# A change to a kernel

A Trainium2 kernel in raw Bass. Each change is traced through the code before it is run; then its result is given, and at the end why.

## The kernel

This version passes the check below. Parts that the changes do not touch are left out, as marked.

~~~python
import math
import concourse.bass as bass
from concourse import mybir
from contextlib import ExitStack
FP32 = mybir.dt.float32
BF16 = mybir.dt.bfloat16
I32 = mybir.dt.int32
ALU = mybir.AluOpType
ACT = mybir.ActivationFunctionType
AX = mybir.AxisListType
P = 128
class Signal:
    def __init__(self, sem, per_layer, before=0):
        self.sem, self.per_layer, self.before = sem, per_layer, before
    def at(self, layer, k):
        return layer * self.per_layer + (self.before + k)
class Chain:
    def __init__(self, eng, sem):
        self.eng, self.sem, self.n = eng, sem, 0
    def step(self, ins):
        ins.then_inc(self.sem, 1)
        self.n += 1
    def wait(self):
        self.eng.wait_ge(self.sem, self.n)
    def restart(self):
        if self.n:
            self.wait()
            self.eng.sem_clear(self.sem)
            self.n = 0
def slot_plan(n_nodes, n_edges, n_tiles):
    mean = (n_edges - n_nodes) / n_nodes
    tail, law, beyond = 1.0, math.exp(-mean), []
    for k in range(4 * int(mean) + 64):
        tail -= law
        beyond.append(n_nodes * max(tail, 0.0))
        law *= mean / (k + 1)
    plan = []
    for t in range(n_tiles):
        most = 0.05 if t == 0 else P * t
        plan.append(next(k for k, b in enumerate(beyond) if b <= most))
    return [max(k, 8) for k in plan[::-1]]
def build(nc, x, src, dst, w_p, b_p, w_q, w_h, w_u, w_mix, v_cols, out):
    N, D = x.shape
    L = w_mix.shape[0]
    E = src.shape[0]
    T = -(-N // P)
    NP = T * P
    LAST = N - (T - 1) * P
    PADS = NP - N
    EP, EC = 125, E // 125
    HC = 25
    HCH = EC // HC
    PLAN = slot_plan(N, E, T)
    KW = PLAN[T - 1]
    STRIDE = 8
    WL = KW + STRIDE
    NW = -(-(E // STRIDE + 1) // 16) * 16
    RW = D + KW + 4
    NODE, DEG, ARCS, START = (KW + i for i in range(4))
    BATCHES = [(0, 7), (7, 13), (13, 19), (19, T)]
    SP_LEN = STRIDE * (NW - 1) + WL
    BINS = 64
    BB = BINS // 4
    GW = 4
    GROUPS = []
    for t in range(T):
        full, rest = divmod(PLAN[t], GW)
        k0 = 0
        for j, nk in enumerate([GW] + [rest] * (rest > 0) + [GW] * (full - 1)):
            GROUPS.append((t, j, k0, nk))
            k0 += nk
    NG = len(GROUPS)
    R = 16
    W = 2 * D + 1
    slot_before, slot_total = [], [0] * R
    for n, (_, _, _, nk) in enumerate(GROUPS):
        slot_total[n % R] += 16 * nk
        slot_before.append(slot_total[n % R])
    tile_groups = [[n for n, g in enumerate(GROUPS) if g[0] == t] for t in range(T)]
    END = {tile_groups[t][-1]: t for t in range(T)}
    CH = [(c, min(4, T - c)) for c in range(0, T, 4)]
    NC = len(CH)
    INV_N = 1.0 / N
    BN_EPS, LN_EPS, STD_EPS, SLOPE, DELTA = 1e-5, 1e-5, 1e-30, 0.01, 4.0
    ctx = ExitStack()
    with ctx:
        def sb(name, shape, dt=FP32):
            return ctx.enter_context(nc.sbuf_tensor(name, shape, dt))
        def sem(name):
            return ctx.enter_context(nc.semaphore(name))
        src_pad = nc.dram_tensor("src_pad", [SP_LEN], I32).ap()
        windows = nc.dram_tensor("windows", [NW, WL], I32).ap()
        rank_dram = nc.dram_tensor("rows_by_rank", [NP, RW], FP32).ap()
        p0_table = nc.dram_tensor("p_by_node", [NP, W], FP32).ap()
        p_table = nc.dram_tensor("p_by_rank", [NP, 2 * D], FP32).ap()
        ident = sb("ident", [P, P])
        ones_d = sb("ones_d", [P, P])
        centre = sb("centre", [P, P])
        node_no = sb("node_no", [P, T], I32)
        plan_sb = sb("plan_sb", [P, T])
# ... lines 101 to 106 left out
        small = sb("small", [P, 6, T])
        key_b = sb("key_b", [P, T], BF16)
        real = sb("real", [P, T])
        rank_i = sb("rank_i", [P, T], I32)
# ... lines 111 to 116 left out
        index = sb("index", [P, T, KW + 4], I32)
# ... lines 118 to 126 left out
        uT = sb("uT", [P, NP])
# ... lines 128 to 130 left out
        G = sb("G", [P, R, GW, W])
        G_flat = G[:, :, :, :].rearrange("p r k f -> p (r k f)")
        def carver(flat, size):
            taken = [0]
            def carve(n):
                at = taken[0]
                taken[0] += n
                assert taken[0] <= size
                return flat[:, at:at + n]
            return carve
# ... lines 141 to 158 left out
        p_nat = carve(T * W).rearrange("p (t f) -> p t f", f=W)
        rows_flat = carve(T * RW)
        rows = rows_flat.rearrange("p (t f) -> p t f", f=RW)
# ... lines 162 to 188 left out
        ex_rank = sb("ex_rank", [P, 1], I32)
        acc = sb("acc", [P, 2, GW, D])
        msq = sb("msq", [P, 2, D])
        var = sb("var", [P, 2, D])
        agg = sb("agg", [P, 2, 4 * D])
        aggT = sb("aggT", [P, 2, 4 * D])
        u_sb = sb("u_sb", [P, 2, D])
        bstats = sb("bstats", [P, T, 6])
        mv = sb("mv", [P, 8])
        fstats = sb("fstats", [P, 4, 6])
        fmv = sb("fmv", [P, 2, 4, 2])
        fsd = sb("fsd", [P, 2, 4])
        ps = ctx.enter_context(nc.psum_tensor("ps", [P, 8, 512], FP32))
        s_const = sem("constants_set")
        s_dst = sem("dst_loaded")
        s_srcp = sem("src_padded")
        s_win = sem("windows_laid")
        s_digits = sem("digit_hots")
        s_hist = sem("digit_hots_used")
        s_cnt = sem("degrees_counted")
        s_deg = sem("degrees_copied")
        s_pre = sem("degree_prefixes")
        s_bins = sem("bin_hots")
        s_places = sem("bin_places")
        s_info = sem("ranks_known")
        s_xpad = sem("x_pad_zeroed")
        s_xn = sem("x_loaded")
        s_row = sem("window_rows_known")
        s_wing = [sem(f"windows_gathered{b}") for b in range(len(BATCHES))]
        s_ready = sem("rows_ready")
        s_rowd = sem("rows_scattered")
# ... lines 220 to 251 left out
        dve_used = Signal(sem("groups_compared"), NG)
        rank_kept = Signal(sem("ranks_kept"), NG)
# ... lines 254 to 296 left out
        def rows_out(c):
            return 16 * sum(CH[i][1] for i in range(c % 2, c + 1, 2))
        block = ctx.enter_context(nc.Block())
        def hot(t):
            return slice(t * P, (t + 1) * P)
        def cols(c):
            t0, nt = CH[c]
            return slice(t0 * P, (t0 + nt) * P)
        def over_bins(ap):
            return ap.rearrange("p (q f) -> p q f", q=4)
        @block.sync
        def _(sp):
# ... lines 309 to 316 left out
            sp.dma_start(windows, bass.AP(tensor=src_pad.tensor, offset=0,
                                          ap=[[STRIDE, NW], [1, WL]])).then_inc(s_win, 16)
            sp.wait_ge(s_xpad, 1)
            sp.dma_start(rows[:, 0:T - 1, 0:D],
                         x[0:(T - 1) * P, :].rearrange("(t p) d -> p t d", p=P)).then_inc(s_xn, 16)
            sp.dma_start(rows[0:LAST, T - 1, 0:D], x[(T - 1) * P:N, :]).then_inc(s_xn, 16)
            sp.wait_ge(s_info, 1)
            for c, (t0, nt) in enumerate(CH):
                sp.wait_ge(s_p0, c + 1)
                sp.dma_start(p0_table[t0 * P:(t0 + nt) * P, :].rearrange("(t p) f -> p t f", p=P),
                             p_nat[:, t0:t0 + nt, :]).then_inc(s_pstored, 16)
            sp.wait_ge(s_rowd, 16 * T)
            sp.dma_start(index[:, :, :], rank_dram[:, D:RW].bitcast(I32).rearrange("(t p) f -> p t f", p=P))\
                .then_inc(s_infor, 16)
            sp.dma_start(x_r[:, :, :], rank_dram[:, 0:D].rearrange("(t p) d -> p t d", p=P)).then_inc(s_xr, 16)
            def of_layer(w, l):
                return w[l]
            def update_weights(l):
                sp.dma_start(w_u_sb[:, :, :], of_layer(w_u, l)).then_inc(s_wu, 16)
                sp.dma_start(w_q_sb[:, :], of_layer(w_q, l)).then_inc(s_wu, 16)
                sp.dma_start(w_h_sb[:, :], of_layer(w_h, l)).then_inc(s_wu, 16)
            def mix_weights(l):
                sp.dma_start(w_mix_sb[:, :], of_layer(w_mix, l)).then_inc(s_wa, 16)
                sp.dma_start(v_sb[:, :], of_layer(v_cols, l)).then_inc(s_wa, 16)
            update_weights(0)
            mix_weights(0)
            for l in range(L - 1):
# ... lines 344 to 347 left out
                update_weights(l + 1)
                for c, (t0, nt) in enumerate(CH):
                    sp.wait_ge(p_copied.sem, p_copied.at(l, c + 1))
                    sp.dma_start(p_table[t0 * P:(t0 + nt) * P, :].rearrange("(t p) f -> p t f", p=P),
# ... lines 352 to 356 left out
        def _(pool):
            g = nc.gpsimd
            g.memset(zeros_i[:, :], 0).then_inc(s_const, 1)
            g.memset(rows[:, T - 1, 0:D], 0.0).then_inc(s_xpad, 1)
            g.iota(digits[:, :, :], [[1, P], [0, HC]], base=0, channel_multiplier=0,
                   allow_small_or_imprecise_dtypes=True).then_inc(s_const, 1)
            g.memset(ones_b[:, :], 1.0)
            g.memset(ones_f[:, :], 1.0)
            g.memset(ones_d[:, :], 1.0 / D)
            g.memset(ident[:, :], 0.0)
            g.memset(centre[:, :], -1.0 / D)
            g.memset(eps_ln[:, :], LN_EPS)
            g.memset(eps_std[:, :], STD_EPS)
            g.memset(two_c[:, :], 2.0)
            for t in range(T):
                g.memset(plan_sb[:, t:t + 1], float(PLAN[t]))
            g.iota(slot_no[:, :, :], [[0, T], [1, KW]], base=0, channel_multiplier=0,
                   allow_small_or_imprecise_dtypes=True)
            g.iota(node_no[:, :], [[P, T]], base=0, channel_multiplier=1).then_inc(s_const, 1)
            pool.wait_ge(s_const, 3)
            g.affine_select(out=ident[:, :], in_=ident[:, :], compare_op=ALU.not_equal, fill=1.0,
                            base=0, pattern=[[-1, P]], channel_multiplier=1)
            g.affine_select(out=centre[:, :], in_=centre[:, :], compare_op=ALU.not_equal, fill=1.0 - 1.0 / D,
                            base=0, pattern=[[-1, P]], channel_multiplier=1)
            g.affine_select(out=before_f[:, :], in_=ones_f[:, :], compare_op=ALU.is_gt, fill=0.0,
                            base=0, pattern=[[1, P]], channel_multiplier=-1)
            g.affine_select(out=before_b[:, :], in_=ones_b[:, :], compare_op=ALU.is_gt, fill=0.0,
                            base=0, pattern=[[1, P]], channel_multiplier=-1).then_inc(s_const, 1)
            pool.wait_ge(s_win, 16)
            pool.wait_ge(s_row, 1)
            for b, (t0, t1) in enumerate(BATCHES):
                for t in range(t0, t1):
                    g.indirect_dma_start(win_i[:, t, :], None, windows,
                                         bass.IndirectOffsetOnAxis(ap=row_i[:, t:t + 1], axis=0),
                                         bounds_check=NW - 1, oob_is_err=False).then_inc(s_wing[b], 16)
            pool.wait_ge(s_info, 1)
            pool.wait_ge(s_xn, 32)
            for b, (t0, t1) in enumerate(BATCHES):
                pool.wait_ge(s_ready, b + 1)
                pool.sem_inc(s_turn, 1)
# ... lines 397 to 400 left out
            def extras(l):
                with pool.If(pool.value_load(extra_i[0:1, T:T + 1], min_val=0, max_val=T * E) > 0):
                    with pool.Fori(0, T) as t:
                        more = pool.value_load(extra_i[0:1, bass.ds(t, 1)], min_val=0, max_val=T * E)
                        with pool.If(more > 0):
                            with pool.Fori(0, more):
                                pool.wait_ge(x_arc, 1)
                                pool.sem_clear(x_arc)
                                g.indirect_dma_start(ex_src[:, :], None,
                                                     src_pad.rearrange("(e a) -> e a", a=1),
                                                     bass.IndirectOffsetOnAxis(ap=ex_arc[:, :], axis=0))\
                                    .then_inc(x_src, 16)
                                pool.wait_ge(x_node, 1)
                                pool.sem_clear(x_node)
                                g.indirect_dma_start(ex_row[:, :], None, p0_table,
                                                     bass.IndirectOffsetOnAxis(ap=ex_node[:, :], axis=0))\
                                    .then_inc(x_p, 16)
                                if l:
                                    pool.wait_ge(x_rank, 1)
                                    pool.sem_clear(x_rank)
                                    g.indirect_dma_start(ex_row[:, 0:2 * D], None, p_table,
                                                         bass.IndirectOffsetOnAxis(ap=ex_rank[:, :], axis=0))\
                                        .then_inc(x_q, 16)
                        pool.nop()
                    pool.nop()
                pool.nop()
            def gather(l):
                for n, (t, _, k0, nk) in enumerate(GROUPS):
                    if n == R:
                        if l == 0:
                            pool.wait_ge(s_extra, 1)
                            pool.sem_inc(s_turn, 1)
                        extras(l)
                    if n >= R:
                        pool.wait_ge(dve_used.sem, dve_used.at(l, n - R + 1))
                        pool.wait_ge(pe_used.sem, pe_used.at(l, n - R + 1))
                        if l == 0:
                            pool.wait_ge(rank_kept.sem, rank_kept.at(l, n - R + 1))
                    for j in range(nk):
                        table, w = (p_table, 2 * D) if l else (p0_table, W)
                        g.indirect_dma_start(G[:, n % R, j, 0:w], None, table,
                                             bass.IndirectOffsetOnAxis(ap=index[:, t, k0 + j:k0 + j + 1], axis=0))\
                            .then_inc(gathered[n % R].sem, 16)
            pool.wait_ge(s_infor, 16)
            pool.wait_ge(s_pstored, 16 * NC)
            for l in range(L):
                if l:
                    pool.wait_ge(p_stored.sem, p_stored.at(l - 1, 16 * NC))
                gather(l)
            for t in range(T):
                pool.wait_ge(f_done, t + 1)
                g.indirect_dma_start(out, bass.IndirectOffsetOnAxis(ap=index[:, t, NODE:NODE + 1], axis=0),
                                     o_sb[:, (t // 4) % 2, (t % 4) * D:(t % 4 + 1) * D], None,
                                     bounds_check=N - 1, oob_is_err=False).then_inc(f_out[(t // 4) % 2], 16)
            for c in (NC - 2, NC - 1):
                pool.wait_ge(f_out[c % 2], rows_out(c))
        @block.tensor
        def _(pe):
            mm = nc.tensor.matmul
            cnt = ps[:, 0, 0:T]
            def count(b, first, last):
                for c in range(HC):
                    ins = mm(cnt, hot_lo[:, b, :, c], hot_hi[:, b, :, c],
                             start=first and c == 0, stop=last and c == HC - 1)
                return ins
            pe.wait_ge(s_digits, 1)
            count(0, True, False).then_inc(s_hist, 1)
# ... lines 468 to 478 left out
            mm(ps[:, 1, 0:T], before_f[:, :], deg[:, :], start=True, stop=True)
            mm(ps[:, 1, 32:32 + T], ones_f[:, :], deg[:, :], start=True, stop=True).then_inc(s_pre, 1)
            pe.wait_ge(s_bins, 1)
            hb = hot_bin[:, :, :].rearrange("p (q b) t -> p q (b t)", q=4)
            for q in range(4):
                mm(ps[:, q, 0:BB * T], before_b[:, :], hb[:, q, :], start=True, stop=True)
                ins = mm(ps[:, 4 + q, 0:BB * T], ones_b[:, :], hb[:, q, :], start=True, stop=True)
            ins.then_inc(s_places, 1)
            pe.wait_ge(s_info, 1)
            pe.wait_ge(s_xn, 32)
            pe.wait_ge(s_wc, 32)
            for s in range(NC + 1):
                if s < NC:
# ... lines 492 to 494 left out
                    for i in range(nt):
                        ins = nc.tensor.transpose(ps[:, s % 2, i * D:(i + 1) * D], rows[:, t0 + i, 0:D], ident[:, :])
                    ins.then_inc(s_nT, 1)
                c = s - 1
                if c >= 0:
# ... lines 500 to 506 left out
                    for i in range(nt):
                        ins = mm(ps[:, 2 + c % 2, i * D:(i + 1) * D], uT[:, hot(t0 + i)], w_p_sb[:, :],
                                 start=False, stop=i == nt - 1)
                    ins.then_inc(s_np, 1)
            pe.wait_ge(s_idx, 1)
            nc.tensor.transpose(ps[0:T, 4, 0:P], small[:, 3, :], ident[:, :]).then_inc(s_gT, 1)
            pe.wait_ge(s_most, 1)
            nc.tensor.transpose(ps[0:1, 5, 0:T], extra_t[:, :], ident[0:T, 0:T]).then_inc(s_mostT, 1)
            def project(l, c):
                t0, nt = CH[c]
                if c == 0:
                    pe.wait_ge(s_wc, 32 * (l + 2))
                pe.wait_ge(h_ready.sem, h_ready.at(l, c + 1))
                if c >= 2:
                    pe.wait_ge(p_added.sem, p_added.at(l, c - 1))
                for i in range(nt):
                    ins = mm(ps[:, 4 + c % 2, i * D:(i + 1) * D], hT[:, hot(t0 + i)], w_p_sb[:, :],
                             start=True, stop=True)
                ins.then_inc(p_ps.sem, 1)
            pe.wait_ge(s_xr, 16)
            pe.wait_ge(s_extra, 1)
            for s in range(NC + 1):
                if s < NC:
                    t0, nt = CH[s]
                    if s >= 2:
                        pe.wait_ge(h_ready.sem, s - 1)
                    for i in range(nt):
                        ins = nc.tensor.transpose(ps[:, s % 2, i * D:(i + 1) * D], x_r[:, t0 + i, :], ident[:, :])
                    ins.then_inc(s_xT, 1)
                if s >= 1:
                    project(-1, s - 1)
            def own_weights(l):
                pe.wait_ge(w_summed.sem, w_summed.at(l, 1))
                mm(ps[:, 7, 0:3 * D], w_q_sb[:, :], w_sum[:, :], start=True, stop=True).then_inc(w_turned.sem, 1)
            def sums(l, n):
                t, j, _, nk = GROUPS[n]
                out_ps = ps[:, t % 2, 0:2 * D]
                if j == 0:
                    if t == 0:
                        pe.wait_ge(extras_done.sem, extras_done.at(l, 1))
                    if t >= 2:
                        pe.wait_ge(var_ready.sem, var_ready.at(l, t - 1))
                    mm(out_ps, ident[:, :], base[:, t, S1:S2 + 1, :].rearrange("p a d -> p (a d)"),
                       start=True, stop=False)
                pe.wait_ge(gathered[n % R].sem, gathered[n % R].at(l, slot_before[n]))
                for k in range(nk):
                    ins = mm(out_ps, ident[:, :], G[:, n % R, k, 0:2 * D],
                             start=False, stop=n in END and k == nk - 1)
                ins.then_inc(pe_used.sem, 1)
            def turn(l, t):
                pe.wait_ge(std_ready.sem, std_ready.at(l, t + 1))
                pe.wait_ge(low_ready.sem, low_ready.at(l, t + 1))
                if t >= 2:
                    pe.wait_ge(agg_copied.sem, agg_copied.at(l, t - 1))
                for i in range(4):
                    ins = nc.tensor.transpose(ps[:, 2 + t % 2, i * D:(i + 1) * D],
                                              agg[:, t % 2, i * D:(i + 1) * D], ident[:, :])
                ins.then_inc(agg_turned.sem, 1)
            def update(l, t):
                z = ps[:, 4 + t % 2, 0:3 * D]
                if t == 0:
                    pe.wait_ge(w_ready.sem, w_ready.at(l, 1))
                if t >= 2:
                    pe.wait_ge(u_ready.sem, u_ready.at(l, t - 1))
                mm(z, hT[:, hot(t)], w_own[:, :], start=True, stop=False)
                pe.wait_ge(agg_copied.sem, agg_copied.at(l, t + 1))
                for i in range(4):
                    ins = mm(z, aggT[:, t % 2, i * D:(i + 1) * D], w_u_sb[:, i, :], start=False, stop=i == 3)
                ins.then_inc(z_done.sem, 1)
            def turn_update(l, t):
                pe.wait_ge(u_ready.sem, u_ready.at(l, t + 1))
                if t >= 2:
                    pe.wait_ge(u_copied.sem, u_copied.at(l, t - 1))
                nc.tensor.transpose(ps[:, 6 + t % 2, 0:D], u_sb[:, t % 2, :], ident[:, :]).then_inc(u_turned.sem, 1)
            def stage_a(l):
                own_weights(l)
                for n in range(NG + 5):
                    if n < NG:
                        sums(l, n)
                    if n - 4 in END:
                        turn_update(l, END[n - 4])
                    if n - 2 in END:
                        update(l, END[n - 2])
                    if n - 1 in END:
                        turn(l, END[n - 1])
            def stage_b(l, next_layer):
                pe.wait_ge(bn_ready.sem, bn_ready.at(l, 1))
                mm(ps[:, 7, 0:1], w_mix_sb[:, :], mv[:, 6:7], start=True, stop=True).then_inc(bias_ps.sem, 1)
                for s in range(NC + 3):
                    c = s
# ... lines 597 to 622 left out
                    if c >= 0 and not next_layer:
# ... lines 624 to 629 left out
                        for i in range(nt):
                            ins = nc.tensor.transpose(ps[:, 6 + c % 2, i * D:(i + 1) * D], hT[:, hot(t0 + i)],
                                                      ident[:, :])
                        ins.then_inc(f_turned, 1)
            for l in range(L):
                stage_a(l)
                stage_b(l, l < L - 1)
        @block.scalar
        def _(act):
            f = nc.scalar.activation
            for s in range(NC + 1):
                if s < NC:
                    act.wait_ge(s_nT, s + 1)
                    f(uT[:, cols(s)], ps[:, s % 2, 0:CH[s][1] * D], ACT.Copy).then_inc(s_nh, 1)
                c = s - 1
                if c >= 0:
# ... lines 646 to 648 left out
                    f(p_nat[:, t0:t0 + nt, 0:D], prod, ACT.Copy)
                    f(p_nat[:, t0:t0 + nt, D:2 * D], prod, ACT.Square).then_inc(s_p0, 1)
            def project(l, c):
                t0, nt = CH[c]
                act.wait_ge(p_added.sem, p_added.at(l, c + 1))
                f(base[:, t0:t0 + nt, SQR, :], base[:, t0:t0 + nt, TOP, :], ACT.Square).then_inc(p_copied.sem, 1)
            for s in range(NC + 2):
                if s < NC:
                    act.wait_ge(s_xT, s + 1)
                    f(hT[:, cols(s)], ps[:, s % 2, 0:CH[s][1] * D], ACT.Copy).then_inc(h_ready.sem, 1)
                if s >= 2:
                    project(-1, s - 2)
            act.wait_ge(s_rows, 1)
            act.wait_ge(s_const, 3)
            f(amp[:, :], deg_r[:, :], ACT.Ln, bias=two_c[:, 0:1]).then_inc(s_lnd, 1)
            def bases(l):
                act.wait_ge(p_copied.sem, p_copied.at(l, 0))
                for c, (t0, nt) in enumerate(CH):
                    f(base[:, t0:t0 + nt, LOW, :], base[:, t0:t0 + nt, TOP, :], ACT.Copy)
                    for t in range(t0, t0 + nt):
                        ins = f(base[:, t, S1:S2 + 1, :], base[:, t, TOP:SQR + 1, :], ACT.Copy,
                                scale=self_w[:, t:t + 1])
                ins.then_inc(base_ready.sem, 1)
            def keep_ranks(l, n):
                t, _, k0, nk = GROUPS[n]
                act.wait_ge(gathered[n % R].sem, gathered[n % R].at(l, slot_before[n]))
                f(index[:, t, k0:k0 + nk], G[:, n % R, 0:nk, 2 * D], ACT.Copy).then_inc(rank_kept.sem, 1)
            def square_mean(l, t):
                act.wait_ge(pe_used.sem, pe_used.at(l, tile_groups[t][-1] + 1))
                if t >= 2:
                    act.wait_ge(var_ready.sem, var_ready.at(l, t - 1))
                f(msq[:, t % 2, :], ps[:, t % 2, 0:D], ACT.Square, scale=rdeg[:, t:t + 1]).then_inc(mean_sq.sem, 1)
            def deviation(l, t):
                act.wait_ge(var_ready.sem, var_ready.at(l, t + 1))
                f(agg[:, t % 2, 2 * D:3 * D], agg[:, t % 2, 3 * D:4 * D], ACT.Sqrt,
                  bias=eps_std[:, 0:1]).then_inc(std_ready.sem, 1)
            def copy_turned(l, t):
                act.wait_ge(agg_turned.sem, agg_turned.at(l, t + 1))
                if t >= 2:
                    act.wait_ge(z_done.sem, z_done.at(l, t - 1))
                f(aggT[:, t % 2, :], ps[:, 2 + t % 2, :], ACT.Copy).then_inc(agg_copied.sem, 1)
            def copy_product(l, t):
                act.wait_ge(z_done.sem, z_done.at(l, t + 1))
                if t >= 2:
                    act.wait_ge(u_turned.sem, u_turned.at(l, t - 1))
                f(u_sb[:, t % 2, :], ps[:, 4 + t % 2, 0:D], ACT.Copy).then_inc(z_copied.sem, 1)
            def copy_update(l, t):
                if t == 0:
                    act.wait_ge(s_wa, 32 * (l + 1))
                act.wait_ge(u_turned.sem, u_turned.at(l, t + 1))
                f(uT[:, hot(t)], ps[:, 6 + t % 2, 0:D], ACT.Identity, bias=v_sb[:, 5:6]).then_inc(u_copied.sem, 1)
            def stage_a(l):
                bases(l)
                for n in range(NG + 5):
                    if n - 4 in END:
                        copy_update(l, END[n - 4])
                    if n - 2 in END:
                        copy_product(l, END[n - 2])
                    if n - 1 in END:
                        deviation(l, END[n - 1])
                        copy_turned(l, END[n - 1])
                    if l == 0 and n < NG:
                        keep_ranks(l, n)
                    if n in END:
                        square_mean(l, END[n])
# ... lines 714 to 760 left out
        def _(dve):
            v = nc.vector
            ch = Chain(dve, s_dch)
            TT, TS, STT = v.tensor_tensor, v.tensor_scalar, v.scalar_tensor_tensor
# ... lines 765 to 772 left out
            def hots(b, at):
                lo = digit_b[:, 0:1, bass.ds(at, HC)]
                hi = digit_b[:, 1:2, bass.ds(at, HC)]
                TT(hot_lo[:, b, :, :], digits[0:EP, :, :], lo.to_broadcast([EP, P, HC]), ALU.is_equal)
                TT(hot_hi[:, b, :, :], digits[0:EP, 0:T, :], hi.to_broadcast([EP, T, HC]),
                   ALU.is_equal).then_inc(s_digits, 1)
# ... lines 779 to 803 left out
            ch.wait()
            TS(row_i[:, :], start_i[:, :], 3, None, ALU.logical_shift_right).then_inc(s_row, 1)
            TT(hot_bin[:, :, :], digits[:, 0:BINS, :],
               key_b[:, :].rearrange("p (a t) -> p a t", a=1).to_broadcast([P, BINS, T]),
               ALU.is_equal).then_inc(s_bins, 1)
            for i in range(3):
                TS(bits_i[:, i, :], start_i[:, :], 2 - i, 1, ALU.logical_shift_right, ALU.bitwise_and)
            v.tensor_copy(node_nat[:, :], node_no[:, :])
            v.tensor_copy(rows_i[:, :, D + NODE], node_no[:, :])
# ... lines 813 to 817 left out
            for q in range(4):
                first = 0.0 if q == 0 else place[:, 0, q * BB * T - 1:q * BB * T]
                ch.step(v.tensor_tensor_scan(place[:, 0, q * BB * T:(q + 1) * BB * T],
                                             place[:, 1, q * BB * T:(q + 1) * BB * T],
                                             ps[:, 4 + q, 0:BB * T], first, ALU.mult, ALU.add))
                ch.wait()
            ch.step(TT(over_bins(place[:, 1, :]), over_bins(place[:, 0, :]), ps[:, 4:8, 0:BB * T], ALU.subtract))
            ch.wait()
            ch.step(TT(over_bins(place[:, 0, :]), over_bins(place[:, 1, :]), ps[:, 0:4, 0:BB * T], ALU.add))
            ch.wait()
            ch.step(TT(place[:, 1, :], place[:, 0, :], hot_bin[:, :, :].rearrange("p b t -> p (b t)"), ALU.mult))
            ch.wait()
            ch.step(v.tensor_reduce(small[:, 4, :], place[:, 1, :].rearrange("p (b t) -> p t b", t=T), AX.X, ALU.add))
            ch.wait()
            v.tensor_copy(rank_i[:, :], small[:, 4, :])
            v.tensor_copy(p_nat[:, :, 2 * D], small[:, 4, :]).then_inc(s_info, 1)
            def win(i, t0, t1, w, o=0):
                return win_f[:, i, :].rearrange("p (t k) -> p t k", k=WL)[:, t0:t1, o:o + w]
            def per_node(ap, t0, t1, w):
                return ap[:, t0:t1].rearrange("p (t a) -> p t a", a=1).to_broadcast([P, t1 - t0, w])
            ch.step(TS(small[:, 1, :], deg[:, :], -1.0, None, ALU.add))
            for b, (t0, t1) in enumerate(BATCHES):
                dve.wait_ge(s_wing[b], 16 * (t1 - t0))
                ch.step(v.tensor_copy(win(0, t0, t1, WL), win_i[:, t0:t1, :]))
                w = WL
                for i, by in enumerate((4, 2, 1)):
                    w -= by
                    ch.wait()
# ... lines 846 to 850 left out
                ch.wait()
                wk = win(1, t0, t1, KW)
                wi = win_i[:, t0:t1, 0:KW].bitcast(FP32)
                slots = slot_no[:, t0:t1, :]
                ch.step(TT(wk, slots, per_node(small[:, 1, :], t0, t1, KW), ALU.is_equal))
                ch.step(TT(wi, win(0, t0, t1, KW), per_node(node_nat, t0, t1, KW), ALU.is_equal))
                ch.wait()
# ... lines 858 to 875 left out
            v.tensor_copy(g_r[:, :], index[:, :, ARCS])
            v.tensor_copy(deg_r[:, :], index[:, :, DEG]).then_inc(s_rows, 1)
            dve.wait_ge(s_rows, 1)
            ch.step(TS(small[:, 0, :], deg_r[:, :], 1.0, None, ALU.add))
# ... lines 880 to 883 left out
            ch.step(TT(self_w[:, :], small[:, 0, :], small[:, 4, :], ALU.subtract))
            TT(small[:, 3, :], g_r[:, :], plan_sb[:, :], ALU.subtract).then_inc(s_idx, 1)
            dve.wait_ge(s_gT, 1)
            v.tensor_reduce(extra_t[:, :], ps[0:T, 4, 0:P], AX.X, ALU.max).then_inc(s_most, 1)
            dve.wait_ge(s_mostT, 1)
            ch.step(v.memset(small[0:1, 1, :], 1.0))
# ... lines 890 to 901 left out
            def project(l, c):
                t0, nt = CH[c]
                if c == 0:
                    dve.wait_ge(s_wc, 32 * (l + 2))
                dve.wait_ge(p_ps.sem, p_ps.at(l, c + 1))
                TT(base[:, t0:t0 + nt, TOP, :], ps[:, 4 + c % 2, 0:nt * D].rearrange("p (t d) -> p t d", d=D),
                   b_p_sb[:, :].rearrange("p (t d) -> p t d", t=1).to_broadcast([P, nt, D]),
                   ALU.add).then_inc(p_added.sem, 1)
            for c in range(NC):
                project(-1, c)
            dve.wait_ge(s_lnd, 1)
            ch.step(TS(amp[:, :], amp[:, :], 1.0 / DELTA, None, ALU.mult))
            ch.wait()
            ch.step(v.reciprocal(att[:, :], amp[:, :]))
            ch.restart()
            def compare(l, n):
                t, j, _, nk = GROUPS[n]
                own = tile_groups[t]
                rest = GROUPS[own[1]][3] < GW
                dve.wait_ge(gathered[n % R].sem, gathered[n % R].at(l, slot_before[n]))
                if j <= rest:
                    return
                here = G[:, n % R, :, 0:D]
                if j == 1 + rest:
                    first, odd = G[:, own[0] % R, :, 0:D], own[1]
                    for i, op in ((0, ALU.max), (1, ALU.min)):
                        ins = TT(acc[:, i, :, :], first, here, op)
                        if rest:
                            ch.step(ins)
                    if rest:
                        ch.wait()
                        w = GROUPS[odd][3]
                        for i, op in ((0, ALU.max), (1, ALU.min)):
                            ins = TT(acc[:, i, 0:w, :], acc[:, i, 0:w, :], G[:, odd % R, 0:w, 0:D], op)
                    ins.then_inc(dve_used.sem, 2 + rest)
                    return
                dve.wait_ge(dve_used.sem, dve_used.at(l, n))
                TT(acc[:, 0, :, :], acc[:, 0, :, :], here, ALU.max)
                TT(acc[:, 1, :, :], acc[:, 1, :, :], here, ALU.min).then_inc(dve_used.sem, 1)
            def own_weights(l):
                dve.wait_ge(s_wu, 48 * (l + 1))
                TT(w_sum[:, :], w_u_sb[:, 0, :], w_u_sb[:, 1, :], ALU.add).then_inc(w_summed.sem, 1)
                dve.wait_ge(w_turned.sem, w_turned.at(l, 1))
                v.tensor_copy(w_own[:, D:3 * D], ps[:, 7, D:3 * D])
                TT(w_own[:, 0:D], ps[:, 7, 0:D], w_h_sb[:, :], ALU.add).then_inc(w_ready.sem, 1)
            def extras(l):
                xc = Chain(dve, s_xch)
                valid, pos, new = ex_f[:, 0:1], ex_f[:, 1:2], ex_f[:, 2:3]
                def of_tile(ap, t):
                    return ap[:, bass.ds(t, 1)]
                def of_base(i, k, t):
                    return base[:, bass.ds(t, 1), i:i + k, :].rearrange("p a k d -> p (a k d)")
                got, used = ex_row[:, 0:2 * D], ex_p[:, 0:2 * D]
                total = dve.value_load(extra_i[0:1, T:T + 1], min_val=0, max_val=T * E)
                with dve.If(total > 0):
                    with dve.Fori(0, T) as t:
                        more = dve.value_load(extra_i[0:1, bass.ds(t, 1)], min_val=0, max_val=T * E)
                        ahead = dve.value_load(extra_i[0:1, bass.ds(t + (T + 1), 1)], min_val=0, max_val=T * E)
                        done = dve.snap(l * total + ahead) if l else ahead
                        done_by_rank = dve.snap((l - 1) * total + ahead) if l > 1 else ahead
                        xc.step(v.tensor_copy(ex_k[:, :], of_tile(plan_sb, t)))
                        xc.restart()
                        with dve.If(more > 0):
# ... lines 965 to 995 left out
            def extremes(l, t):
                dve.wait_ge(dve_used.sem, dve_used.at(l, tile_groups[t][-1] + 1))
                if t >= 2:
                    dve.wait_ge(agg_turned.sem, agg_turned.at(l, t - 1))
                both = ((0, ALU.max), (1, ALU.min))
                for i, op in both:
                    ch.step(TT(acc[:, i, 0:2, :], acc[:, i, 0:2, :], acc[:, i, 2:4, :], op))
                ch.wait()
                for i, op in both:
                    ch.step(TT(acc[:, i, 0, :], acc[:, i, 0, :], acc[:, i, 1, :], op))
                ch.wait()
                ch.step(TT(agg[:, t % 2, 0:D], acc[:, 0, 0, :], base[:, t, TOP, :], ALU.max))
                TT(agg[:, t % 2, D:2 * D], acc[:, 1, 0, :], base[:, t, LOW, :], ALU.min).then_inc(low_ready.sem, 1)
            def variance(l, t):
                dve.wait_ge(mean_sq.sem, mean_sq.at(l, t + 1))
                ch.step(STT(var[:, t % 2, :], ps[:, t % 2, D:2 * D], rdeg[:, t:t + 1], msq[:, t % 2, :],
                            ALU.mult, ALU.subtract))
                ch.wait()
                TS(agg[:, t % 2, 3 * D:4 * D], var[:, t % 2, :], 0.0, None, ALU.max).then_inc(var_ready.sem, 1)
            def combine(l, t):
                U, z = u_sb[:, t % 2, :], ps[:, 4 + t % 2, :]
                dve.wait_ge(z_copied.sem, z_copied.at(l, t + 1))
                ch.step(STT(U, z[:, D:2 * D], amp[:, t:t + 1], U, ALU.mult, ALU.add))
                ch.wait()
                STT(U, z[:, 2 * D:3 * D], att[:, t:t + 1], U, ALU.mult, ALU.add).then_inc(u_ready.sem, 1)
            def statistics(l, t):
                dve.wait_ge(u_copied.sem, u_copied.at(l, t + 1))
                n = PADS if t == 0 else 0
                ch.step(v.bn_stats(bstats[:, t, :], uT[:, t * P + n:(t + 1) * P]))
            def stage_a(l):
                own_weights(l)
                dve.wait_ge(base_ready.sem, base_ready.at(l, 1))
                if l:
                    dve.wait_ge(p_stored.sem, p_stored.at(l - 1, 16 * NC))
                dve.sem_inc(s_dturn, 1)
                extras(l)
                dve.sem_inc(extras_done.sem, 1)
                for n in range(NG + 7):
                    if n - 6 in END:
                        statistics(l, END[n - 6])
                    if n - 4 in END:
                        combine(l, END[n - 4])
                    if n - 1 in END:
                        variance(l, END[n - 1])
                    if n < NG:
                        compare(l, n)
                        if n in END:
                            extremes(l, END[n])
                ch.wait()
                ch.step(v.bn_aggr(mv[:, 0:2], bstats[:, :, :].rearrange("p t s -> p (t s)")))
                ch.wait()
                TS(mv[:, 2:3], mv[:, 1:2], INV_N, BN_EPS, ALU.mult, ALU.add).then_inc(bn_var.sem, 1)
                dve.wait_ge(s_wa, 32 * (l + 1))
                dve.wait_ge(bn_sd.sem, bn_sd.at(l, 1))
                ch.step(STT(mv[:, 4:5], mv[:, 5:6], math.sqrt(INV_N), v_sb[:, 0:1], ALU.mult, ALU.mult))
                ch.wait()
                ch.step(TS(w_mix_bn[:, :], w_mix_sb[:, :], mv[:, 4:5], None, ALU.mult))
                ch.step(TT(mv[:, 7:8], mv[:, 0:1], mv[:, 4:5], ALU.mult))
                ch.wait()
                TT(mv[:, 6:7], v_sb[:, 1:2], mv[:, 7:8], ALU.subtract).then_inc(bn_ready.sem, 1)
                dve.wait_ge(bias_ps.sem, bias_ps.at(l, 1))
                TT(mix_bias[:, :], ps[:, 7, 0:1], v_sb[:, 2:3], ALU.add).then_inc(bias_ready.sem, 1)
# ... lines 1058 to 1077 left out
            def stage_b(l, next_layer):
                for s in range(NC + 3):
# ... lines 1080 to 1086 left out
                    if c < NC:
                        w = CH[c][1] * D
                        t_c = cb[:, 0, c % 2, 0:w]
                        dve.wait_ge(biased.sem, biased.at(l, c + 1))
                        STT(t_c, t_c, SLOPE, t_c, ALU.mult, ALU.max).then_inc(leaked.sem, 1)
                    c = s - 2
                    if 0 <= c < NC:
# ... lines 1094 to 1099 left out
                        ch.wait()
                        TS(cb[:, 2, c % 2, 0:w], hT[:, cols(c)], 0.0, None, ALU.min).then_inc(negpart.sem, 1)
                    c = s - 3
                    if c >= 0 and next_layer:
# ... lines 1104 to 1110 left out
def kernel(x, src, dst, L0_gnn_Mw, L0_gnn_Mb, L0_gnn_Uw, L0_gnn_Ub, L0_gnn_bn_g, L0_gnn_bn_b,
# ... lines 1112 to 1116 left out
    L, D = Mw.shape[0], Mw.shape[1]
# ... lines 1118 to 1126 left out
    args = [nc.dram_tensor(f"in_{k}", a.shape, mybir.dt.from_np(a.dtype), kind="ExternalInput").ap()
            for k, a in arrays.items()]
    out = nc.dram_tensor("out_h", arrays["x"].shape, FP32, kind="ExternalOutput").ap()
# ... lines 1130 to 1133 left out
~~~

## The check

Each version is built for the chip and then run in the instruction-level simulator with its race detector on. The run must end, and the outputs must be finite and agree with the reference within bounds. A version can fail by a data race, a semaphore race, a deadlock, NaN or inf, wrong values, a read of memory that it has not written, or a refusal by the build. The simulator fills memory that was never written with NaN and refuses most reads of bytes that still belong to an earlier tile.

## Change 1, to the kernel above

~~~diff
--- before.py
+++ after.py
@@ -37,8 +37,14 @@
     plan = []
     for t in range(n_tiles):
         most = 0.05 if t == 0 else P * t
-        plan.append(next(k for k, b in enumerate(beyond) if b <= most))
-    return [max(k, 8) for k in plan[::-1]]
+        slots = max(next(k for k, b in enumerate(beyond) if b <= most), 8)
+        held = min(P, n_nodes - P * t)
+        rows = []
+        for b in beyond[:slots]:
+            spread = math.sqrt(b * max(1.0 - b / n_nodes, 0.0))
+            rows.append(min(held, max(math.ceil(b + 2.0 * spread + 3.0) - P * t, 1)))
+        plan.append(rows)
+    return plan[::-1]
 def build(nc, x, src, dst, w_p, b_p, w_q, w_h, w_u, w_mix, v_cols, out):
     N, D = x.shape
     L = w_mix.shape[0]
@@ -51,7 +57,7 @@
     HC = 25
     HCH = EC // HC
     PLAN = slot_plan(N, E, T)
-    KW = PLAN[T - 1]
+    KW = len(PLAN[T - 1])
     STRIDE = 8
     WL = KW + STRIDE
     NW = -(-(E // STRIDE + 1) // 16) * 16
@@ -64,16 +70,18 @@
     GW = 4
     GROUPS = []
     for t in range(T):
-        full, rest = divmod(PLAN[t], GW)
-        k0 = 0
-        for j, nk in enumerate([GW] + [rest] * (rest > 0) + [GW] * (full - 1)):
-            GROUPS.append((t, j, k0, nk))
-            k0 += nk
+        rows, k0, j = PLAN[t], 0, 0
+        while k0 < len(rows):
+            nk = 1
+            while k0 + nk < len(rows) and nk < GW and (j < 2 or rows[k0 + nk] > rows[k0] - 24):
+                nk += 1
+            GROUPS.append((t, j, k0, nk, rows[k0] if j != 1 else rows[0]))
+            k0, j = k0 + nk, j + 1
     NG = len(GROUPS)
     R = 16
     W = 2 * D + 1
     slot_before, slot_total = [], [0] * R
-    for n, (_, _, _, nk) in enumerate(GROUPS):
+    for n, (_, _, _, nk, _) in enumerate(GROUPS):
         slot_total[n % R] += 16 * nk
         slot_before.append(slot_total[n % R])
     tile_groups = [[n for n, g in enumerate(GROUPS) if g[0] == t] for t in range(T)]
@@ -369,7 +377,11 @@
             g.memset(eps_std[:, :], STD_EPS)
             g.memset(two_c[:, :], 2.0)
             for t in range(T):
-                g.memset(plan_sb[:, t:t + 1], float(PLAN[t]))
+                g.memset(plan_sb[:, t:t + 1], 0.0)
+                for gt, _, k0, nk, m in GROUPS:
+                    if gt == t:
+                        g.memset(plan_sb[0:m, t:t + 1], float(k0 + nk))
+            g.memset(acc[:, :, :, :], 0.0)
             g.iota(slot_no[:, :, :], [[0, T], [1, KW]], base=0, channel_multiplier=0,
                    allow_small_or_imprecise_dtypes=True)
             g.iota(node_no[:, :], [[P, T]], base=0, channel_multiplier=1).then_inc(s_const, 1)
@@ -425,7 +437,7 @@
                     pool.nop()
                 pool.nop()
             def gather(l):
-                for n, (t, _, k0, nk) in enumerate(GROUPS):
+                for n, (t, _, k0, nk, m) in enumerate(GROUPS):
                     if n == R:
                         if l == 0:
                             pool.wait_ge(s_extra, 1)
@@ -438,8 +450,8 @@
                             pool.wait_ge(rank_kept.sem, rank_kept.at(l, n - R + 1))
                     for j in range(nk):
                         table, w = (p_table, 2 * D) if l else (p0_table, W)
-                        g.indirect_dma_start(G[:, n % R, j, 0:w], None, table,
-                                             bass.IndirectOffsetOnAxis(ap=index[:, t, k0 + j:k0 + j + 1], axis=0))\
+                        g.indirect_dma_start(G[0:m, n % R, j, 0:w], None, table,
+                                             bass.IndirectOffsetOnAxis(ap=index[0:m, t, k0 + j:k0 + j + 1], axis=0))\
                             .then_inc(gathered[n % R].sem, 16)
             pool.wait_ge(s_infor, 16)
             pool.wait_ge(s_pstored, 16 * NC)
@@ -539,7 +551,7 @@
                 pe.wait_ge(w_summed.sem, w_summed.at(l, 1))
                 mm(ps[:, 7, 0:3 * D], w_q_sb[:, :], w_sum[:, :], start=True, stop=True).then_inc(w_turned.sem, 1)
             def sums(l, n):
-                t, j, _, nk = GROUPS[n]
+                t, j, _, nk, m = GROUPS[n]
                 out_ps = ps[:, t % 2, 0:2 * D]
                 if j == 0:
                     if t == 0:
@@ -550,7 +562,7 @@
                        start=True, stop=False)
                 pe.wait_ge(gathered[n % R].sem, gathered[n % R].at(l, slot_before[n]))
                 for k in range(nk):
-                    ins = mm(out_ps, ident[:, :], G[:, n % R, k, 0:2 * D],
+                    ins = mm(out_ps, ident[0:m, :], G[0:m, n % R, k, 0:2 * D],
                              start=False, stop=n in END and k == nk - 1)
                 ins.then_inc(pe_used.sem, 1)
             def turn(l, t):
@@ -670,9 +682,9 @@
                                 scale=self_w[:, t:t + 1])
                 ins.then_inc(base_ready.sem, 1)
             def keep_ranks(l, n):
-                t, _, k0, nk = GROUPS[n]
+                t, _, k0, nk, m = GROUPS[n]
                 act.wait_ge(gathered[n % R].sem, gathered[n % R].at(l, slot_before[n]))
-                f(index[:, t, k0:k0 + nk], G[:, n % R, 0:nk, 2 * D], ACT.Copy).then_inc(rank_kept.sem, 1)
+                f(index[0:m, t, k0:k0 + nk], G[0:m, n % R, 0:nk, 2 * D], ACT.Copy).then_inc(rank_kept.sem, 1)
             def square_mean(l, t):
                 act.wait_ge(pe_used.sem, pe_used.at(l, tile_groups[t][-1] + 1))
                 if t >= 2:
@@ -829,8 +841,11 @@
             ch.wait()
             ch.step(v.tensor_reduce(small[:, 4, :], place[:, 1, :].rearrange("p (b t) -> p t b", t=T), AX.X, ALU.add))
             ch.wait()
-            v.tensor_copy(rank_i[:, :], small[:, 4, :])
-            v.tensor_copy(p_nat[:, :, 2 * D], small[:, 4, :]).then_inc(s_info, 1)
+            ch.step(v.tensor_copy(rank_i[:, :], small[:, 4, :]))
+            ch.wait()
+            ch.step(TS(rank_i[:, :], rank_i[:, :], P - 1, None, ALU.bitwise_xor))
+            ch.wait()
+            v.tensor_copy(p_nat[:, :, 2 * D], rank_i[:, :]).then_inc(s_info, 1)
             def win(i, t0, t1, w, o=0):
                 return win_f[:, i, :].rearrange("p (t k) -> p t k", k=WL)[:, t0:t1, o:o + w]
             def per_node(ap, t0, t1, w):
@@ -915,29 +930,18 @@
             ch.step(v.reciprocal(att[:, :], amp[:, :]))
             ch.restart()
             def compare(l, n):
-                t, j, _, nk = GROUPS[n]
-                own = tile_groups[t]
-                rest = GROUPS[own[1]][3] < GW
+                t, j, _, nk, m = GROUPS[n]
                 dve.wait_ge(gathered[n % R].sem, gathered[n % R].at(l, slot_before[n]))
-                if j <= rest:
+                if j == 0:
                     return
-                here = G[:, n % R, :, 0:D]
-                if j == 1 + rest:
-                    first, odd = G[:, own[0] % R, :, 0:D], own[1]
-                    for i, op in ((0, ALU.max), (1, ALU.min)):
-                        ins = TT(acc[:, i, :, :], first, here, op)
-                        if rest:
-                            ch.step(ins)
-                    if rest:
-                        ch.wait()
-                        w = GROUPS[odd][3]
-                        for i, op in ((0, ALU.max), (1, ALU.min)):
-                            ins = TT(acc[:, i, 0:w, :], acc[:, i, 0:w, :], G[:, odd % R, 0:w, 0:D], op)
-                    ins.then_inc(dve_used.sem, 2 + rest)
-                    return
-                dve.wait_ge(dve_used.sem, dve_used.at(l, n))
-                TT(acc[:, 0, :, :], acc[:, 0, :, :], here, ALU.max)
-                TT(acc[:, 1, :, :], acc[:, 1, :, :], here, ALU.min).then_inc(dve_used.sem, 1)
+                here = G[0:m, n % R, 0:nk, 0:D]
+                if j == 1:
+                    so_far = [G[0:m, (n - 1) % R, :, 0:D]] * 2
+                else:
+                    dve.wait_ge(dve_used.sem, dve_used.at(l, n))
+                    so_far = [acc[0:m, i, 0:nk, :] for i in range(2)]
+                TT(acc[0:m, 0, 0:nk, :], so_far[0], here, ALU.max)
+                TT(acc[0:m, 1, 0:nk, :], so_far[1], here, ALU.min).then_inc(dve_used.sem, 2 if j == 1 else 1)
             def own_weights(l):
                 dve.wait_ge(s_wu, 48 * (l + 1))
                 TT(w_sum[:, :], w_u_sb[:, 0, :], w_u_sb[:, 1, :], ALU.add).then_inc(w_summed.sem, 1)
@@ -1021,7 +1025,7 @@
             def statistics(l, t):
                 dve.wait_ge(u_copied.sem, u_copied.at(l, t + 1))
                 n = PADS if t == 0 else 0
-                ch.step(v.bn_stats(bstats[:, t, :], uT[:, t * P + n:(t + 1) * P]))
+                ch.step(v.bn_stats(bstats[:, t, :], uT[:, t * P:(t + 1) * P - n]))
             def stage_a(l):
                 own_weights(l)
                 dve.wait_ge(base_ready.sem, base_ready.at(l, 1))
~~~

### Trace

1. Hunks in order.
 - `slot_plan` returns, per tile, a list of row counts, one per slot. `KW` becomes `len(PLAN[T - 1])`.
 - `GROUPS` gains a fifth field `m`. Groups end at 4 slots, or from j = 2 on when rows drop by 24.
 - Pool: `plan_sb` is written by overlapping memsets on partitions 0:m, and `acc` is zeroed.
 - Pool gather: `G[0:m, ...]` and `index[0:m, ...]`.
 - PE `sums`: K = m. ACT `keep_ranks`: 0:m.
 - DVE: `rank_i` is XORed with 127, and `p_nat[:, :, 2 * D]` is copied from it.
 - `compare` is rewritten around `acc` and `dve_used`.
 - `statistics` drops the tail of tile 0 instead of its head.

2. Rank order. Is the heaviest row at partition 0? PLAN grows with the tile number, so ranks ascend with degree. XOR 127 flips the low seven bits: rank 0 goes to 127 and rank 128 to 255, each inside its tile. That is a permutation within each tile. The pads had ranks 0..PADS-1, since the old statistics skipped columns 0..PADS-1. They now sit at 127 down to 128-PADS. `uT[:, t * P:(t + 1) * P - n]` with n = PADS keeps 0..LAST-1. The count of columns is unchanged, so `bn_aggr` and `INV_N` still fit.

3. XOR operands. `rank_i` is I32 and is filled by a copy counted in `ch`. `ch.wait()` precedes the in-place XOR, and another `ch.wait()` precedes the copy to `p_nat`, which increments `s_info`. Users that wait on `s_info` therefore see the final ranks. The Trainium skill's page on DVE scalar operands says XOR is exact on raw bits. The copy from I32 to FP32 holds small integers.

4. Row counts. Are they monotone? The term b + 2·spread + 3 can fall with growing b only when N - b is below about 1. There it exceeds N, so `min(held, ...)` clips it. The rows are effectively non-increasing within a tile.

5. Are real rows left out at slot 0? For list position t (0 = heaviest), rows[0] = min(held, ceil(b0 + 2·spread + 3) - P·t). With a mean of 9 or more and N near 2500, b0 is within 0.4 of N, so rows[0] = held. That is 128 for every tile but the lightest, and LAST for tile 0. A mean near 4 would give about 2471 and leave real rows with acc = 0, a wrong max/min. The sizes N and E are not printed. `BINS = 64`, the floor of 8 slots and E being a multiple of 3125 point to a larger mean. This stays a small risk.

6. Group building by hand. Every tile has at least 8 slots. j = 0 takes 4 (`j < 2` disables the drop test), and j = 1 takes 4 with m = rows[0]. So `[G[0:m, (n - 1) % R, :, 0:D]] * 2` has shape [m, 4, D], matching `here` with nk = 4, and group n-1 has the same m. For j >= 2, m = rows[k0], which is the largest of the group. Those slots exist only where b > P·t, so m is at least 4. A one-row gather with a [1, 1] index does not arise.

7. `plan_sb`. For tile t the values 4, 8, ... are written on shrinking partitions, so each row ends with the slots gathered for it, and pads with 0. Arcs beyond are counted by `g_r - plan_sb` and its maximum per tile. `ex_k` is copied as [P, 1] from `plan_sb`, so each row can start at its own k. The use of `ex_k` and the middle of `self_w` are left out (lines 880 to 883 and 965 to 995), so no claim is made on them. The printed interface is elementwise.

8. Overlapping Pool memsets of `plan_sb` have no wait between them. Can the 0.0 land after the count? The hazard in the Trainium skill's GPSIMD page is a read of partitions that a different core wrote. Here each partition belongs to one core, which begins the next instruction after its share of the previous one. The result is ordered per partition. Whether the race detector counts same-queue write after write is not stated; this is the riskiest spot.

9. `acc` memset against DVE. The memset precedes `iota(node_no)`, whose increment is the third of `s_const`. DVE copies `node_no` long before the first `compare`; its wait lies in an omitted part. The DVE also waits `gathered`, from DMAs that Pool issues after its own `s_const` wait at 3. The order holds.

10. `compare` counts. j = 0 adds 0, j = 1 adds 2 and the others add 1, so the sum is NG per layer, matching `Signal(..., NG)`. With a tile starting at n = 0: compare(1) brings 2, and a compare(2) of the same tile would wait at(l, 2), satisfied. For a middle tile starting at s: compare(s+1) brings s+2, and compare(s+2) waits for s+2. The increment rides on the min instruction, issued after the max on the DVE. Do the acc writes at j = 1 collide with `extremes` of the previous tile? Its acc writes end in `ch.wait()`; its last reads precede the step that `variance` waits for with `ch.wait()`, one trip later and ahead of the new writes.

11. Unwritten bytes. `here` is limited to 0:m and 0:nk, written by this group's DMAs. `keep_ranks` has the same limits. `sums` uses `G[0:m]` with `ident[0:m, :]`: output [128, 2D], K = m starting at partition 0, adding zero outside m. That is legal, in one bank, after the full-height base matmul with `start=True`. `extremes` reads all 128 rows of acc: rows at or above LAST in tile 0 are zero at first and hold finite values later. NaN does not enter.

12. Slot reuse. Gather n waits `dve_used` at n-R+1, `pe_used` and `rank_kept`. A j = 0 group is released only by the +2 of its j = 1. A heavy tile of some 40 slots makes about 10 to 14 groups, and two groups suffice for the first release, so R = 16 does not block. `slot_total` still counts 16·nk, and SWDGE posts all 16 increments for any shape.

13. Pipeline lags. END markers stay at least two groups apart, so `variance`, `turn` and `update` keep their order. The closing trips NG+5 and NG+7 are untouched. Layer 1 gathers `p_table` through `index[0:m]`, exactly the rows that `keep_ranks` rewrote with XORed ranks.

14. Padding nodes. `p0_table` has NP rows, and the final scatter drops pads by bounds check. `index[:, t, NODE]` follows the scattered rows, so output goes to the right node.

15. Weighing. No printed line yields a certain fault. Remaining risks: the detector's view of the `plan_sb` overwrite, the unseen extras arithmetic with a per-row start, and the mean degree in step 5. The riskiest new access is the full-height read of `acc` in `extremes`, closed by `g.memset(acc[:, :, :, :], 0.0)` with m = held at j = 1. The forecast is a pass.

Verdict before the run: it passes the check (chance of passing: 77 in 100).

### Result

The version failed with a data race.

~~~text
RaceCondition: Single-core race (core 0)
WRITE(plan_sb) without proper synchronization with prior op WRITE(plan_sb) which is Pool instruction #17, but this WRITE is only synchronized with Pool instructions through #4.
Prior Instruction I-147 :  PL Memset out=[dt.float32@plan_sb_set:[[25, 128], [1, 1]]] mode=Const constant=0 
Current Instruction I-148 :  PL Memset out=[dt.float32@plan_sb_set:[[25, 53], [1, 1]]] mode=Const constant=1082130432 
~~~

## Trying a fix

Step 8 named it. I-147 is the 0.0 memset over 128 partitions of `plan_sb`; I-148 writes 4.0 (1082130432) over 53 of them with no wait between. Every nested memset of a column needs one; a Pool chain on its own semaphore leaves `s_const` counts alone.

~~~diff
--- before.py
+++ after.py
@@ -209,4 +209,5 @@
         ps = ctx.enter_context(nc.psum_tensor("ps", [P, 8, 512], FP32))
         s_const = sem("constants_set")
+        s_plan = sem("plan_rows_set")
         s_dst = sem("dst_loaded")
         s_srcp = sem("src_padded")
@@ -377,9 +378,11 @@
             g.memset(eps_std[:, :], STD_EPS)
             g.memset(two_c[:, :], 2.0)
+            plan_chain = Chain(pool, s_plan)
             for t in range(T):
-                g.memset(plan_sb[:, t:t + 1], 0.0)
+                plan_chain.step(g.memset(plan_sb[:, t:t + 1], 0.0))
                 for gt, _, k0, nk, m in GROUPS:
                     if gt == t:
-                        g.memset(plan_sb[0:m, t:t + 1], float(k0 + nk))
+                        plan_chain.wait()
+                        plan_chain.step(g.memset(plan_sb[0:m, t:t + 1], float(k0 + nk)))
             g.memset(acc[:, :, :, :], 0.0)
             g.iota(slot_no[:, :, :], [[0, T], [1, KW]], base=0, channel_multiplier=0,
~~~

Each memset of a column now starts only after all earlier `plan_sb` memsets have completed, so the largest count wins on every row. The semaphore reaches T + NG and Pool waits only for its own finished increments, so no deadlock arises. The values are those intended. One more semaphore is a small cost. The larger risk is a fault this race hid, above all in the left-out extras arithmetic with per-row starts. Chance of passing: 77 in 100.

The patched version passed the check.

The run confirms that a Pool wait before each nested `plan_sb` memset ends the reported race and that it hid no second fault that this check finds; the patched version was not run on a chip. The forecast's "Each memset of a column now starts only after all earlier" is too wide: the 0.0 memset, first in its column, has no wait, nor needs one.

## Why change 1 failed

By the message, issue order on Pool does not order two writes of the same bytes for the race detector. The passing kernel wrote each column of `plan_sb` once.

On a chip (not run) the failing pair should be harmless. Both operands start at partition 0, so each partition belongs to the same Q7 core, and the Trainium skill's GPSIMD page says that a core starts the next instruction after finishing its share of the last. Only the checker objects. The patch gives the race detector the order it asks for; by this argument it changes no value on a chip.

The trace in hindsight. The forecast before the run was wrong. Step 8 reached the exact lines and the right question, "Can the 0.0 land after the count?". It closed with "The result is ordered per partition", an argument about cores. That argument serves the chip, but the check also runs a race detector, and step 8 left its rule open as "not stated".

The printed code shows the discipline expected. `ident` and `centre` are filled by memset, then `pool.wait_ge(s_const, 3)` stands before the `affine_select` that rewrites them on the same engine from the same start partition. The DVE likewise puts `ch.step` and `ch.wait()` between dependent writes of `acc` in `extremes`. The new loop has neither, and every tile has at least two groups that overwrite its column, so the exposure was certain on every build. Step 15 held that no printed line yields a certain fault, and it named the read of `acc` as the riskiest access after step 8 had called the `plan_sb` overwrite the riskiest spot.

Step 5 also guessed "N near 2500". The message's partition step of 25 for `plan_sb` is T, which puts N between 3073 and 3200. If 53 is `LAST` itself, which is likely, N is 3125. The guess did not decide the case. The pass of the patched version bears out that the other risks listed in step 15 did not fail this check.

To carry over. When a change makes one Pool compute instruction overwrite bytes that an earlier one writes, look for a semaphore increment and wait between them; that the same core serves both may spare the chip but does not satisfy the race detector.
